# A change to a kernel

A Trainium2 kernel in raw Bass. Each change is traced through the code before it is run; then its result is given, and at the end why.

## The inputs

From the reference program:

~~~python
kernel_name = 'mk_decoder_postln_d2_seqx_r8_653d2b'
~~~

The reference program's inputs, by name, type and shape:

~~~text
x: float32 [4, 256, 256]
ctx_512: float32 [4, 256, 64]
L0_attn_q_a_w: float32 [256, 192]
L0_attn_q_a_ln_w: float32 [192]
L0_attn_q_b_w: float32 [192, 6144]
L0_attn_kv_a_w: float32 [256, 128]
L0_attn_kv_a_ln_w: float32 [64]
L0_attn_kv_b_w: float32 [64, 8192]
L0_attn_o_w: float32 [4096, 256]
L0_xattn_Wq: float32 [64, 64]
L0_xattn_Wk: float32 [64, 64]
L0_xattn_gamma_raw: float32 []
L0_ffn_Wr: float32 [256, 7]
L0_ffn_br: float32 [7]
L0_ffn_gate_bias: float32 [7]
L0_ffn_Wup: float32 [7, 256, 256]
L0_ffn_bup: float32 [7, 256]
L0_ffn_Wgate: float32 [7, 256, 256]
L0_ffn_bgate: float32 [7, 256]
L0_ffn_Wdown: float32 [7, 256, 256]
L0_ffn_bdown: float32 [7, 256]
L0_ffn_Wsu: float32 [256, 256]
L0_ffn_bsu: float32 [256]
L0_ffn_Wsg: float32 [256, 256]
L0_ffn_bsg: float32 [256]
L0_ffn_Wsd: float32 [256, 256]
L0_ffn_bsd: float32 [256]
L1_attn_Wqkv: float32 [256, 768]
L1_attn_bqkv: float32 [768]
L1_attn_Wout: float32 [256, 256]
L1_attn_bout: float32 [256]
L1_xattn_W_k: float32 [64, 64]
L1_xattn_b_k: float32 [64]
L1_xattn_ln_gamma: float32 [256]
L1_xattn_ln_beta: float32 [256]
L1_ffn_w_gate: float32 [1024, 256]
L1_ffn_w_up: float32 [1024, 256]
L1_ffn_w_down: float32 [256, 1024]
~~~

## The kernel

This version passes the check below. Parts that the changes do not touch are left out, as marked.

~~~python
from contextlib import ExitStack
import numpy as np
import concourse.bass as bass
from concourse import mybir
F32 = mybir.dt.float32
F32R = mybir.dt.float32r
U32 = mybir.dt.uint32
I32 = mybir.dt.int32
ALU = mybir.AluOpType
ACT = mybir.ActivationFunctionType
AX = mybir.AxisListType.X
P = 128
B, S, D = 4, 256, 256
T = B * S
NT = T // P
TB = S // P
DC = D // P
HALF = 512
NHALF = T // HALF
TH = HALF // P
CTX = 64
NH, QLR, KVLR, DR, DN, DV = 32, 192, 64, 64, 128, 128
QREST = QLR - P
DQK = DN + DR
GH = 4
NG = NH // GH
NEG = -1.0e30
Q0 = KVLR + DR
TOPK = int(S * 0.3)
ROUNDS = (TOPK - 1) // 8 + 1
E_ROUTED = 7
NE = E_ROUTED + 1
H1, HD1 = 16, 16
HS1 = 32
HEADS_PER_TILE = P // HD1
G1 = H1 // GH
HID = 1024
HT = HID // P
MT = 2
NU = NHALF * HT // MT
LN_EPS = 1e-5
SCALE0 = float(DQK) ** -0.5
SCALE1 = float(HD1) ** -0.5
RSQRT_SEED, NEWTON_STEPS = float(0x5F3759DF), 3
U_EXPERT, U_QKV, U_FFN = NG, NG + NE, NG + NE + 1
N_UNITS = U_FFN + NU
class Pair:
    def __init__(self, hi, lo):
        self.hi, self.lo = hi, lo
    def __getitem__(self, key):
        return Pair(self.hi[key], self.lo[key])
def plain(ap):
    return ap.bitcast(F32)
class Signal:
    def __init__(self, sem, keys):
        self.sem = sem
        self.at = {key: n + 1 for n, key in enumerate(keys)}
    def __getitem__(self, key):
        return self.sem, self.at[key]
class Own:
    def __init__(self, sem):
        self.sem, self.n = sem, 0
    def __call__(self, ins):
        ins.then_inc(self.sem, 1)
        self.n += 1
        return self.sem, self.n
    @property
    def now(self):
        return self.sem, self.n
class Waits:
    def __init__(self, engine):
        self.engine, self.seen = engine, {}
    def wait_ge(self, sem, value):
        if self.seen.get(id(sem), 0) < value:
            self.engine.wait_ge(sem, value)
            self.seen[id(sem)] = value
class Turns:
    def __init__(self):
        self.place, self.before, self.latest = {}, {}, {}
    def take(self, turn, place):
        self.place[turn], self.before[turn] = place, self.latest.get(place)
        self.latest[place] = turn
class Ring:
    def __init__(self, turns, places):
        self.turns, self.places, self.n = turns, places, 0
    def take(self, turn):
        self.turns.take(turn, self.places[self.n % len(self.places)])
        self.n += 1
def attention_group(b, g):
    return [[("q", b, g)], [("qT", b, g)], [("s", b, g, 0)], [("s", b, g, 1), ("norm", b, g, 0)],
            [("norm", b, g, 1), ("pT", b, g, 0)], [("pT", b, g, 1)], [("pv", b, g)], [("out", b, g)]]
def group_weights(g):
    return [[("w_q", g)], [("w_v", g)]]
def learned_adjacency():
    steps = [[("adj_gate",), ("adj_qk", 0)], [("adj_qk", 1)]]
    for b in range(B):
        steps += [[("adj_sim", b)]] + [[("adj_top", b, k)] for k in range(ROUNDS)]
        steps += [[("adj_mask", b, i)] for i in range(TB)] + [[("adj_T", b)]]
    return steps
def after_attention(b):
    return [[("att_stats", b)], [("att_mix", b)], [("mix_norm", b)], [("xT", "experts", b)],
            [("route_gate", b)], [("route_soft", b)], [("route_T", b)], [("route_bias", b)]]
def expert(e, h):
    return [[("e_u", e, h)], [("e_gate", e, h)], [("e_split", e, h)], [("e_down", e, h)]]
def after_experts(h):
    return ([[("exp_stats", h)], [("exp_norm", h)]] + [[]] * (2 * h)
            + [[("xT", "attn1", 2 * h + i)] for i in range(2)])
def project_qkv(b):
    return [[("qkv", b)], [("qkvT", b)]]
def attention1_group(b, g):
    return [[("mask1", b, g)], [], [("s1", b, g, 0)], [("s1", b, g, 1), ("norm1", b, g, 0)],
            [("norm1", b, g, 1), ("pT1", b, g, 0)], [("pT1", b, g, 1)], [("pv1", b, g)], [("out1", b, g)]]
def bilinear(b):
    parts = [("xT", "bilinear", b)], [("bi_kv", b)], [("bi_sim", b)]
    middle = [sum(parts, [])] if b == B - 1 else list(parts)
    return ([[("bi_stats", b)], [("bi_norm", b)]] + middle
            + [[("sim_stats", b)], [("sim_norm", b)], [("sim_max", b)], [("sim_exp", b)], [("sim_mix", b)],
               [("ffn_norm", b)], [("xT", "ffn", b)]])
def ffn(h, m):
    return [[("f_up", h, m)], [("f_split", h, m)], [("f_down", h, m)]]
def after_ffn(h):
    return [[("out_stats", h)], [("out_norm", h)]]
# ... lines 123 to 134 left out
    def run(steps):
        for step in steps:
            while not all(n in done for n in needs.get(step, ())):
                advance()
            plan.append(step)
            done.add(step)
            if step in follow:
                background.append(list(follow[step]))
    def advance():
        for task in list(background):
            if task:
                run(task.pop(0))
            else:
                background.remove(task)
# ... lines 149 to 188 left out
PLAN = make_plan()
def stages(*names):
    return [step for step in PLAN if step[0] in names]
def build(nc, a, out_dram):
    with ExitStack() as ctx:
        write_program(nc, ctx, a, out_dram)
def write_program(nc, ctx, a, out_dram):
    def room(side="left"):
        stack = ctx.enter_context(ExitStack())
        def sb(name, shape, dt=F32):
            return stack.enter_context(nc.sbuf_tensor(name, shape, dt, side=side))
        return stack, sb
    def several(sb, name, n, shape, dt=F32):
        return [sb(f"{name}{i}", shape, dt) for i in range(n)]
    def pair(sb, name, shape):
        return Pair(sb(name + "_hi", shape, F32R), sb(name + "_lo", shape, F32R))
    def pairs(sb, name, n, shape):
        return [pair(sb, f"{name}{i}", shape) for i in range(n)]
    bank = [ctx.enter_context(nc.psum_tensor(f"bank{i}", [P, 512], F32)) for i in range(8)]
# ... lines 208 to 214 left out
    qaT = xT_pair
# ... lines 216 to 222 left out
    RAW, SPLIT = GH * (QLR + 2 * KVLR + D) + 2 * GH * DR, 3 * DC * D
# ... lines 224 to 240 left out
    w_out1 = sb("w_out1", [P, G1, D])
# ... lines 242 to 264 left out
    low = sb("low", [P, NT, Q0 + QLR + QREST])
# ... lines 266 to 278 left out
    v_tok = several(sb, "v_tok", 2, [P, TB, H1, HS1])
# ... lines 280 to 366 left out
    def signal(name, keys):
        names.append(name)
        return Signal(ctx.enter_context(nc.semaphore(name)), list(keys))
    def keys(name, *tails):
        every = [tuple(k) for n, *k in PLAN if n == name]
        for tail in tails:
            every = [k + (t,) for k in every for t in tail]
        return every
    def heads(name):
        return [(b, g, 2 * half + i) for n, b, g, half in stages(name) for i in range(2)]
# ... lines 377 to 381 left out
    q_ready = signal("q_ready", keys("q", range(TB)))
# ... lines 383 to 406 left out
    f_down_ready = signal("f_down_ready", keys("f_down"))
    low_even = signal("low_even", range(0, NT, 2))
    q_scaled = signal("q_scaled", range(NT))
    lowT_hi = signal("lowT_hi", [k for h in range(NHALF) for k in ((h, 0), (h, 1), (h, "key"))])
    rot_hi = signal("rot_hi", keys("w_q"))
    abs_hi = signal("abs_hi", keys("w_q"))
    vo_hi = signal("vo_hi", keys("w_v"))
    q_lat = signal("q_lat", keys("q", range(TB)))
# ... lines 415 to 454 left out
    for step in PLAN:
        split_order += ["router"] if step[0] == "router_in" else splits.get(step, [])
    split_hi = signal("split_hi", split_order)
    split_lo = signal("split_lo", split_order)
    low_odd = signal("low_odd", range(1, NT, 2))
    squared = signal("squared", range(NT))
    low_rsqrt = signal("low_rsqrt", range(NHALF))
    key_lat = signal("key_lat", range(NT))
    qaT_lo = signal("qaT_lo", [(h, c) for h in range(NHALF) for c in range(2)])
    rot_rest = signal("rot_rest", keys("w_q"))
    abs_rest = signal("abs_rest", keys("w_q"))
    vo_lo = signal("vo_lo", keys("w_v"))
    rope_parts = signal("rope_parts", keys("q", range(TB)))
    top = signal("top", [k + (r,) for k in heads("s") for r in range(2)])
    inverse = signal("inverse", heads("norm"))
    ctx_lo = signal("ctx_lo", keys("pv"))
    y_added = signal("y_added", keys("out"))
    adj_masked = signal("adj_masked", keys("adj_mask"))
    adj_done = signal("adj_done", keys("adj_T"))
    kv_tok_done = signal("kv_tok_done", [0])
    xT_lo = signal("xT_lo", [k for k in keys("xT") if k[0] != "bilinear"])
    seeded = signal("seeded", [s for s in PLAN if s in in_stat.place and s[0] != "down" and s != ("out_stats", 1)])
    x_normed = signal("x_normed", [(n, b) for n, *k in stages("att_mix", "mix_norm", "exp_norm", "bi_norm", "sim_norm",
                                                              "ffn_norm", "out_norm")
                                   for b in ([2 * k[0], 2 * k[0] + 1] if n in ("exp_norm", "out_norm") else k)])
    route_added = signal("route_added", keys("route_gate"))
    route_shifted = signal("route_shifted", keys("route_soft"))
    route_probs = signal("route_probs", keys("route_soft"))
    route_T_copied = signal("route_T_copied", keys("route_T"))
    route_done = signal("route_done", keys("route_bias"))
    e_u_lo = signal("e_u_lo", keys("e_u", range(DC)))
    e_g_lo = signal("e_g_lo", keys("e_split", range(DC)))
    e_added = signal("e_added", keys("e_down", range(TH)))
    qk_biased = signal("qk_biased", keys("qkv", range(TB)))
    qk_sin = signal("qk_sin", keys("qkv", range(TB)))
    v_biased = signal("v_biased", keys("qkv"))
    top1 = signal("top1", [k + (r,) for k in heads("s1") for r in range(2)])
    inverse1 = signal("inverse1", heads("norm1"))
    normed1_dve = signal("normed1_dve", heads("norm1"))
    y1_added = signal("y1_added", range(B))
    bi_max = signal("bi_max", keys("sim_max"))
    f_mult = signal("f_mult", keys("f_up"))
    f_g_lo = signal("f_g_lo", keys("f_split"))
    y2_added = signal("y2_added", [(h, i) for h in range(NHALF) for i in range(2)])
    key_rot = signal("key_rot", range(NHALF))
    q_twice = signal("q_twice", range(NT))
    rot_lo = signal("rot_lo", keys("w_q"))
    q_rot = signal("q_rot", keys("q", range(TB)))
    normed = signal("normed", heads("norm"))
    newton = signal("newton", [k for k in seeded.at])
    zeroed = signal("zeroed", ["w_out1", "router", "v_tok"])
    gated = signal("gated", keys("e_gate", range(DC)))
    qk_roped = signal("qk_roped", keys("qkv", range(TB)))
    masked_q = signal("masked_q", keys("mask1"))
    normed1 = signal("normed1", heads("norm1"))
    ln_scaled = signal("ln_scaled", keys("sim_norm"))
    own_dve, own_pool = (ctx.enter_context(nc.semaphore(n)) for n in ("own_dve", "own_pool"))
    names += ["own_dve", "own_pool"]
    def dma_semaphore(name):
        names.append(name)
        return ctx.enter_context(nc.semaphore(name))
    loaded = {n: dma_semaphore(f"loaded_{n}") for n in
              ("xT", "low", "const", "identity", "x", "ctx", "xattn", "attn1", "router")}
    raw_loaded = [[dma_semaphore(f"raw{i}_{part}") for part in "ab"] for i in range(2)]
    stored = [dma_semaphore(f"stored{b}") for b in range(B)]
    N_LOADS = {"xT": 1, "low": 2, "const": 4, "identity": 1, "x": 1, "ctx": 1, "xattn": 6, "attn1": 7 + GH, "router": 10}
    def landed(name):
        return loaded[name], 16 * N_LOADS[name]
    UNIT_LOADS = [(5, 2)] * NG + [(3, 0)] * NE + [(1, 0)] + [(3, 0)] * NU
    def raw_landed(n, part=0):
        return raw_loaded[n % 2][part], 16 * sum(UNIT_LOADS[m][part] for m in range(n % 2, n + 1, 2))
    def group_raw(g):
        t = w_raw[g % 2]
        cuts = np.cumsum([0, GH * QLR, GH * KVLR, 2 * GH * DR, GH * KVLR, GH * D])
        nope, k_lat, rot, v_lat, o = (t[:, int(m):int(n)] for m, n in zip(cuts[:-1], cuts[1:]))
        return (nope.rearrange("p (h q) -> p h q", h=GH), k_lat.rearrange("p (h d) -> p h d", h=GH),
                rot.rearrange("p (c h d) -> p c h d", c=2, h=GH), v_lat.rearrange("p (h d) -> p h d", h=GH),
                o.rearrange("p (h n) -> p h n", h=GH))
    N_Q = 2 * GH * P
    def group_q(g):
        w = w_split[g % 2]
        return Pair(*(t[:, 0:N_Q].rearrange("p (c h d) -> p c h d", c=2, h=GH) for t in (w.hi, w.lo)))
    def group_out(g):
        w = w_split[g % 2]
        return Pair(*(t[:, N_Q:].rearrange("p (j n) -> p j n", n=D) for t in (w.hi, w.lo)))
    def expert_view(t):
        return t[:, 0:SPLIT].rearrange("p (i c n) -> p i c n", i=3, c=DC)
    def expert_w(e):
        w = w_split[(U_EXPERT + e) % 2]
        return Pair(expert_view(w.hi), expert_view(w.lo))
    def qkv_view(t):
        return t[:, 0:SPLIT].rearrange("p (c n) -> p c n", c=DC)
    def qkv_w():
        w = w_split[U_QKV % 2]
        return Pair(qkv_view(w.hi), qkv_view(w.lo))
    N_GU = 2 * DC * MT * P
    def ffn_view(t):
        return (t[:, 0:N_GU].rearrange("p (i c n) -> p i c n", i=2, c=DC),
                t[:, N_GU:N_GU + MT * D].rearrange("p (m n) -> p m n", n=D))
    def ffn_w(u):
        w = w_split[(U_FFN + u) % 2]
        return [Pair(hi, lo) for hi, lo in zip(ffn_view(w.hi), ffn_view(w.lo))]
    def split_part(unit, i):
        raw, w = w_raw[unit % 2], w_split[unit % 2]
        if unit < U_QKV:
            return expert_view(raw)[:, i, :, :], Pair(expert_view(w.hi)[:, i, :, :], expert_view(w.lo)[:, i, :, :])
        if unit == U_QKV:
            return qkv_view(raw), Pair(qkv_view(w.hi), qkv_view(w.lo))
        views = [ffn_view(t) for t in (raw, w.hi, w.lo)]
        src, hi, lo = (v[0][:, i, :, :] if i < 2 else v[1] for v in views)
        return src, Pair(hi, lo)
    def split_room(unit, i):
        if unit < U_EXPERT + 2:
            g = NG - 2 + unit - U_EXPERT
            return [q_ready[B - 1, g, TB - 1] if i < 2 else out_ready[B - 1, g]]
        if unit < U_QKV:
            e = unit - U_EXPERT - 2
# ... lines 572 to 578 left out
    def batch_tiles(b):
        return range(TB * b, TB * b + TB)
    def cols(b):
        return slice(b * S, (b + 1) * S)
    def bank_left(turn):
# ... lines 584 to 586 left out
        return {
            "qaT": lambda: qaT_lo[tuple(k)], "keyT": lambda: lowT_hi[k[0], "key"],
            "absorb": lambda: abs_rest[tuple(k)], "vo": lambda: vo_lo[tuple(k)],
            "q": lambda: qT_copied[tuple(k)], "s": lambda: top[(*k, 1)], "pT": lambda: pT_copied[tuple(k)],
# ... lines 591 to 607 left out
    def bank_of(turn):
        return bank[banks.place[turn]]
    def bank_free(turn):
        before = banks.before[turn]
        return [] if before is None else [bank_left(before)]
    def probs_free(turn):
        before = in_probs.before[turn]
        if before is None:
            return []
        name, *k = before
        return {
            "s": lambda: [pT_ready[tuple(k)]], "s1": lambda: [pT1_ready[tuple(k)]],
            "e_u": lambda: [e_u_lo[tuple(k)], gated[tuple(k)]], "e_gate": lambda: [e_g_lo[tuple(k)]],
            "qk": lambda: [qkvT_ready[tuple(k)]], "f_up": lambda: [f_g_lo[tuple(k)]],
        }[name]()
    def probsT_free(turn):
        before = in_probsT.before[turn]
        if before is None:
            return []
        name, *k = before
        return [pv_ready[tuple(k)] if name == "pT" else pv1_ready[tuple(k)] if name == "pT1" else qk_roped[k[0], TB - 1]]
    def soft_free(turn):
        before = in_soft.before[turn]
        if before is None:
            return []
        return [normed[before[1:]] if before[0] == "s" else normed1[before[1:]]]
    def xT_room(tag, b):
        if tag == "experts":
            return q_ready[b, NG - 1, TB - 1]
        if tag == "attn1":
            return e_u_ready[NE - 1, b // 2, DC - 1]
        return v_ready[b,]
# ... lines 640 to 642 left out
        def __init__(self, n, every):
            self.n, self.every = n, list(every)
            self.at = {k: i for i, k in enumerate(self.every)}
        def place(self, *k):
            return self.at[k] % self.n
        def free(self, signal, *k, tail=()):
            i = self.at[k] - self.n
            return [] if i < 0 else [signal[self.every[i] + tail]]
# ... lines 651 to 656 left out
    def tensor_program(t):
        w = Waits(t)
        def mm(out, lhsT, rhs, start=True, stop=True, shared=False):
            return t.matmul(out, lhsT, rhs, start=start, stop=stop, skip_group_check=shared)
        def mm3(out, lhsT, rhs, start=True, stop=True, shared=False):
            mm(out, lhsT.hi, rhs.hi, start, False, shared)
            mm(out, lhsT.hi, rhs.lo, False, False, shared)
            return mm(out, lhsT.lo, rhs.hi, False, stop, shared)
        def mm3_chunks(out, terms):
            for c, (lhsT, rhs) in enumerate(terms):
                last = mm3(out, lhsT, rhs, c == 0, c == len(terms) - 1)
            return last
        def transpose(out, in_):
            rows = in_.shape[0]
            return t.transpose(out, in_, ident[0:rows, 0:rows])
        def wait_bank(turn):
            for s in bank_free(turn):
                w.wait_ge(*s)
            return bank_of(turn)
        for name, *k in PLAN:
            if name == "down":
                h, = k
                for tile in tiles_of[h]:
                    w.wait_ge(*landed("xT"))
                    w.wait_ge(*landed("low"))
                    out = wait_bank(("low", tile))[:, 0:Q0 + QLR]
                    mm(out, xT[:, 0, tile * P:(tile + 1) * P], w_down0[:, 0, :], True, False)
                    mm(out, xT[:, 1, tile * P:(tile + 1) * P], w_down0[:, 1, :], False, True).then_inc(low_ready.sem, 1)
            elif name == "down_T":
                w.wait_ge(*landed("identity"))
                for h in range(NHALF):
                    for c in range(2):
                        out = wait_bank(("qaT", h, c))
                        for i, tile in enumerate(tiles_of[h]):
                            w.wait_ge(*q_scaled[tile])
                            w.wait_ge(*q_twice[tile])
                            ins = transpose(out[:, i * P:(i + 1) * P], low[:, tile, Q0 + c * P:Q0 + (c + 1) * P])
                        ins.then_inc(lowT_ready.sem, 1)
                    w.wait_ge(*key_rot[h])
                    out = wait_bank(("keyT", h))
                    for i, tile in enumerate(tiles_of[h]):
                        w.wait_ge(*key_lat[tile])
                        ins = transpose(out[:, i * P:(i + 1) * P], key_tok[:, tile, :])
                    ins.then_inc(lowT_ready.sem, 1)
            elif name == "w_q":
                g, = k
                nope, k_lat, _, _, _ = group_raw(g)
                w.wait_ge(*raw_landed(g, 0))
                out = wait_bank(("absorb", g))[:, :].rearrange("p (c h d) -> p c h d", c=2, h=GH)
                for i in range(GH):
                    mm(out[:, 0, i, :], nope[:, i, 0:P], k_lat[:, i, :])
                    for at in (0, QREST):
                        ins = mm(out[at:at + QREST, 1, i, :], nope[:, i, P:], k_lat[:, i, :], shared=True)
                ins.then_inc(absorbed.sem, 1)
            elif name == "w_v":
                g, = k
                _, _, _, v_lat, o = group_raw(g)
                w.wait_ge(*raw_landed(g, 1))
                out = wait_bank(("vo", g))
                for i in range(GH):
                    ins = mm(out[i % 2 * KVLR:(i % 2 + 1) * KVLR, i // 2 * D:(i // 2 + 1) * D],
                             v_lat[:, i, :], o[:, i, :], shared=True)
                ins.then_inc(vo_ready.sem, 1)
            elif name == "q":
                b, g = k
                w_q = group_q(g)
                w.wait_ge(*rot_lo[g,])
                w.wait_ge(*rot_rest[g,])
                w.wait_ge(*abs_rest[g,])
                w.wait_ge(*qaT_lo[NHALF - 1, 1])
                for i, tile in enumerate(batch_tiles(b)):
                    out = wait_bank(("q", b, g, i))[:, :]
                    at = slice(tile * P, (tile + 1) * P)
                    mm3(out, qaT[:, 0, at], w_q[:, 0, :, :], True, False)
                    mm(out, qaT.hi[:, 1, at], w_q.hi[:, 1, :, :], False, False)
                    mm(out, qaT.lo[0:QREST, 1, at], w_q.hi[0:QREST, 1, :, :], False, True).then_inc(q_ready.sem, 1)
            elif name == "qT":
                b, g = k
                for i in range(TB):
                    w.wait_ge(*q_lat[b, g, i])
                    w.wait_ge(*q_rot[b, g, i])
                    src = q_tok[q_tok_place(b, g, i)]
                    for h in range(GH):
                        ins = transpose(bank_of(("q", b, g, i))[:, h * P:(h + 1) * P], src[:, h, :])
                    ins.then_inc(qT_ready.sem, 1)
            elif name == "s":
                b, g, half = k
                w.wait_ge(*qT_copied[b, g, TB - 1])
                w.wait_ge(*lowT_hi[NHALF - 1, "key"])
                q, keys_b = qT[qT_place(b, g)], keyT[:, cols(b)]
                for h in (2 * half, 2 * half + 1):
                    out = wait_bank(("s", b, g, h))
                    mm(out[:, 0:S], q[:, h, P:S], keys_b)
                    mm(out[:, S:S + P], q[:, h, 0:P], keys_b[:, 0:P]).then_inc(scored.sem, 1)
            elif name == "pT":
                b, g, half = k
                for h in (2 * half, 2 * half + 1):
                    p = probs[in_probs.place["s", b, g, h]]
                    w.wait_ge(*normed[b, g, h])
                    out = wait_bank(("pT", b, g, h))
                    transpose(out[:, 0:P], p[:, S:S + P])
                    transpose(out[:, P:2 * P], p[:, 0:P])
                    transpose(out[:, 2 * P:3 * P], p[:, P:S]).then_inc(pT_ready.sem, 1)
            elif name == "pv":
                b, g = k
                t0, t1 = batch_tiles(b)
                w.wait_ge(*key_lat[NT - 1])
                bank_pv = wait_bank(("pv", b, g))
                for h in range(GH):
                    out = bank_pv[h % 2 * KVLR:(h % 2 + 1) * KVLR, h // 2 * S:(h // 2 + 1) * S]
                    p = probsT[in_probsT.place["pT", b, g, h]]
                    w.wait_ge(*pT_copied[b, g, h])
                    mm(out, key_tok[:, t0, 0:KVLR], p[:, 0:S], True, False, True)
                    mm(out[:, P:S], key_tok[:, t1, 0:KVLR], p[:, S:S + P], False, True, True).then_inc(pv_ready.sem, 1)
            elif name == "out":
                b, g = k
# ... lines 773 to 780 left out
            elif name == "adj_qk":
# ... lines 782 to 784 left out
                for h in range(NHALF):
                    out = wait_bank(("adj_qk", i, h))[0:CTX, :]
                    mm(out, w_qk_x[:, i, :], ctxT[:, h * HALF:(h + 1) * HALF]).then_inc(adj_qk_ready.sem, 1)
            elif name == "adj_sim":
                b, = k
                w.wait_ge(*adj_qk_copied[1, NHALF - 1])
                for i, tile in enumerate(batch_tiles(b)):
                    out = wait_bank(("adj_sim", b, i))[:, 0:S]
                    mm(out, qk_x[:, 0, tile * P:(tile + 1) * P], qk_x[:, 1, cols(b)]).then_inc(sim_ready.sem, 1)
            elif name == "adj_T":
                b, = k
# ... lines 796 to 802 left out
            elif name == "ctx_tok":
                w.wait_ge(*landed("xattn"))
                w.wait_ge(*landed("ctx"))
                out = wait_bank(("ctx_tok",))[:, :].rearrange("p (t d) -> p t d", d=CTX)
                for tile in range(NT):
                    ins = mm(out[:, tile, :], ctxT[:, tile * P:(tile + 1) * P], w_kv_x[:, :])
                ins.then_inc(ctx_ready.sem, 1)
            elif name == "ctx_T":
                for h in range(NHALF):
                    out = wait_bank(("ctx_T", h))[0:CTX, :]
                    mm(out, w_kv_x[:, :], ctxT[:, h * HALF:(h + 1) * HALF]).then_inc(ctx_ready.sem, 1)
            elif name == "xT":
                tag, b = k
# ... lines 816 to 822 left out
            elif name == "route_gate":
                b, = k
                w.wait_ge(*split_lo["router"])
                w.wait_ge(*xT_lo["experts", b])
                out = wait_bank(("route_gate", b))[:, 0:TB * NE].rearrange("p (t e) -> p t e", e=NE)
# ... lines 828 to 838 left out
            elif name == "route_bias":
                b, = k
                w.wait_ge(*route_T_copied[b,])
                w.wait_ge(*landed("router"))
                out = wait_bank(("route_bias", b))
                for i in range(TB):
                    ins = mm(out[:, i * D:(i + 1) * D], probs_eT[b % 2][:, i * P:(i + 1) * P], b_down[:, :])
                ins.then_inc(route_ready.sem, 1)
            elif name == "e_u":
# ... lines 848 to 978 left out
    def scalar_program(s):
        w = Waits(s)
        def copy(out, in_, **kw):
            return s.activation(out, in_, ACT.Copy, **kw)
        for step in PLAN:
# ... lines 984 to 988 left out
                        copy(low[:, tile, 0:Q0 + QLR], bank_of(("low", tile))[:, 0:Q0 + QLR]).then_inc(low_even.sem, 1)
            elif name == "down_scale":
# ... lines 991 to 993 left out
                for i, tile in enumerate(tiles_of[h]):
                    w.wait_ge(*q_twice[tile])
                    q = low[:, tile, Q0:Q0 + QLR]
                    copy(q, q, scale=r[:, i:i + 1]).then_inc(q_scaled.sem, 1)
            elif name == "down_T":
                w.wait_ge(*landed("const"))
                for h in range(NHALF):
                    at = slice(h * HALF, (h + 1) * HALF)
                    for c in range(2):
                        w.wait_ge(*lowT_ready[h, c])
                        copy(qaT.hi[:, c, at], bank_of(("qaT", h, c))[:, :], scale=q_ln[:, c:c + 1]).then_inc(lowT_hi.sem, 1)
                    w.wait_ge(*lowT_ready[h, "key"])
                    copy(keyT[:, at], bank_of(("keyT", h))[:, :]).then_inc(lowT_hi.sem, 1)
            elif name == "w_q":
# ... lines 1008 to 1011 left out
                if g >= 2:
                    w.wait_ge(*out_ready[B - 1, g - 2])
                copy(w_q.hi[:, :, :, KVLR:], rot).then_inc(rot_hi.sem, 1)
                w.wait_ge(*absorbed[g,])
                out = bank_of(("absorb", g))[:, :].rearrange("p (c h d) -> p c h d", c=2, h=GH)
                copy(w_q.hi[:, :, :, 0:KVLR], out).then_inc(abs_hi.sem, 1)
            elif name == "w_v":
                g, = k
                w.wait_ge(*vo_ready[g,])
                copy(group_out(g).hi, bank_of(("vo", g))[:, :].rearrange("p (j n) -> p j n", n=D)).then_inc(vo_hi.sem, 1)
            elif name == "q":
                b, g = k
                for i in range(TB):
                    dst = q_tok[q_tok_place(b, g, i)]
                    src = bank_of(("q", b, g, i))[:, :].rearrange("p (h d) -> p h d", d=P)
                    w.wait_ge(*q_ready[b, g, i])
                    w.wait_ge(*rope_parts[b, g, i])
                    for free in q_tok_turns.free(qT_ready, b, g, i):
# ... lines 1030 to 1096 left out
            elif name == "router_in":
                w.wait_ge(*landed("router"))
                copy(w_router.hi[:, :, :], w_router_in[:, :, :]).then_inc(split_hi.sem, 1)
            elif name == "route_soft":
# ... lines 1101 to 1197 left out
    def vector_program(v):
        w, own = Waits(v), Own(own_dve)
        def ts(out, in0, s1, s2, op0, op1=None):
            if op1 is None:
                return v.tensor_scalar(out, in0, s1, None, op0)
            return v.tensor_scalar(out, in0, s1, s2, op0, op1)
        def tt(out, in0, in1, op):
            return v.tensor_tensor(out, in0, in1, op)
        def stt(out, in0, s, in1, op0, op1):
            return v.scalar_tensor_tensor(out=out, in0=in0, scalar=s, in1=in1, op0=op0, op1=op1)
        def seed(ve, r, src, eps):
            own(ts(ve, src, eps, None, ALU.add))
            w.wait_ge(*own.now)
            own(ts(r.bitcast(I32), ve.bitcast(I32), 1, None, ALU.logical_shift_right))
            w.wait_ge(*own.now)
            return ts(r.bitcast(I32), r.bitcast(I32), -1.0, RSQRT_SEED, ALU.mult, ALU.add)
        def newton_steps(ve, r, s):
            for _ in range(NEWTON_STEPS):
                w.wait_ge(*own.now)
                own(stt(s, r, -0.5, r, ALU.mult, ALU.mult))
                w.wait_ge(*own.now)
                own(tt(s, s, ve, ALU.mult))
                w.wait_ge(*own.now)
                last = stt(r, s, 1.5, r, ALU.add, ALU.mult)
                if _ < NEWTON_STEPS - 1:
                    own(last)
            return last
# ... lines 1225 to 1241 left out
        def normalise(step, tiles):
            place = in_stat.place[step]
            if step in seeded.at:
                w.wait_ge(*newton[step])
            else:
                w.wait_ge(*own.now)
            for i, (dst, src) in enumerate(tiles):
                ins = ts(dst, src, bn[place][:, i, 6:7], stat[place][:, 1, i:i + 1], ALU.subtract, ALU.mult)
                if i % TB == TB - 1:
                    ins.then_inc(x_normed.sem, 1)
        def maxima(name, b, g, h):
            regions, scale, sig, ready = ((SCORES0, SCALE0, top, scored) if name == "s" else (SCORES1, SCALE1, top1, scored1))
            p, st = probs[in_probs.place[name, b, g, h]], soft[in_soft.place[name, b, g, h]]
            w.wait_ge(*ready[b, g, h])
            for free in probs_free((name, b, g, h)) + soft_free((name, b, g, h)):
                w.wait_ge(*free)
            for r, (at, mask) in enumerate(regions):
                v.tensor_tensor_reduce(out=p[:, at], in0=bank_of((name, b, g, h))[:, at], in1=mask, scale=-scale,
                                       scalar=3.0e38, op0=ALU.add, op1=ALU.min,
                                       accum_out=st[:, 0, r:r + 1]).then_inc(sig.sem, 1)
        def batch_rows(t, b):
            return t[:, TB * b:TB * b + TB, :]
        def two(t):
            return t[:, :].rearrange("p (t d) -> p t d", d=D)
        rows_of_sim, gate_ready = {}, []
        for step in PLAN:
# ... lines 1268 to 1274 left out
                                      bank_of(("low", tile))[:, 0:Q0 + QLR]).then_inc(low_odd.sem, 1)
# ... lines 1276 to 1299 left out
            elif name == "down_T":
                for h in range(NHALF):
                    at = slice(h * HALF, (h + 1) * HALF)
                    for c in range(2):
                        n = (P, QREST)[c]
                        w.wait_ge(*lowT_hi[h, c])
                        stt(qaT.lo[0:n, c, at], bank_of(("qaT", h, c))[0:n, :], q_ln[0:n, c:c + 1],
                            plain(qaT.hi[0:n, c, at]), ALU.mult, ALU.subtract).then_inc(qaT_lo.sem, 1)
            elif name == "w_q":
                g, = k
# ... lines 1310 to 1312 left out
                twice = w_q.hi[QREST:, 1, :, KVLR:]
                tt(twice, rot[QREST:, 1, :, :], plain(twice), ALU.subtract).then_inc(rot_rest.sem, 1)
                out = bank_of(("absorb", g))[:, :].rearrange("p (c h d) -> p c h d", c=2, h=GH)
                w.wait_ge(*abs_hi[g,])
                tt(w_q.lo[:, 0, :, 0:KVLR], out[:, 0, :, :], plain(w_q.hi[:, 0, :, 0:KVLR]), ALU.subtract)
                twice = w_q.hi[QREST:, 1, :, 0:KVLR]
                tt(twice, out[QREST:, 1, :, :], plain(twice), ALU.subtract).then_inc(abs_rest.sem, 1)
            elif name == "w_v":
                g, = k
# ... lines 1322 to 1325 left out
            elif name == "q":
                b, g = k
                for i in range(TB):
# ... lines 1329 to 1332 left out
                    sin_hi = rope0[:, i, 1, hd:DR].unsqueeze(1).to_broadcast([P, GH, hd])
                    w.wait_ge(*q_ready[b, g, i])
                    for free in rope_turns.free(q_rot, b, g, i):
                        w.wait_ge(*free)
# ... lines 1337 to 1406 left out
            elif name == "ctx_tok":
                w.wait_ge(*ctx_ready["tok"])
                w.wait_ge(*landed("xattn"))
                tt(kv_tok[:, :, :], bank_of(("ctx_tok",))[:, :].rearrange("p (t d) -> p t d", d=CTX),
                   kv_bias_row[:, :].unsqueeze(1).to_broadcast([P, NT, CTX]), ALU.add).then_inc(kv_tok_done.sem, 1)
            elif name == "xT":
                tag, b = k
                if tag != "bilinear":
                    w.wait_ge(*xT_hi[tag, b])
                    tt(xT_pair.lo[:, :, cols(b)], bank_of(("xT", tag, b))[:, :].rearrange("p (c s) -> p c s", s=S),
                       plain(xT_pair.hi[:, :, cols(b)]), ALU.subtract).then_inc(xT_lo.sem, 1)
            elif name == "att_stats":
                b, = k
# ... lines 1420 to 1436 left out
            elif name == "route_gate":
# ... lines 1438 to 1441 left out
                w.wait_ge(*route_ready[step])
                w.wait_ge(*landed("router"))
                if b >= 3:
                    w.wait_ge(*route_probs[b - 3,])
# ... lines 1446 to 1525 left out
            elif name == "qkv":
# ... lines 1527 to 1543 left out
                w.wait_ge(*v_ready[b,])
                w.wait_ge(*zeroed["v_tok"])
                if b >= 2:
                    w.wait_ge(*pv1_ready[b - 2, G1 - 1, GH - 1])
# ... lines 1548 to 1601 left out
            elif name == "f_split":
                h, m = k
                w.wait_ge(*f_g_hi[h, m])
                tt(g1_pair[m % 2].lo[:, :], probs[in_probs.place["f_up", h, m]][:, :], plain(g1_pair[m % 2].hi[:, :]),
                   ALU.subtract).then_inc(f_g_lo.sem, 1)
            elif name == "f_down":
# ... lines 1608 to 1622 left out
    def pool_program(g_):
        w, own = Waits(g_), Own(own_pool)
        def ts(out, in0, s1, s2, op0, op1):
            return g_.tensor_scalar(out, in0, s1, s2, op0, op1)
        def tt(out, in0, in1, op):
            return g_.tensor_tensor(out, in0, in1, op)
        def newton_steps(step):
            place, n = in_stat.place[step], len(tiles_of[0]) if step[0] in ("exp_stats", "out_stats") else TB
            ve, r, s_ = (stat[place][:, j, 0:n] for j in range(3))
            w.wait_ge(*seeded[step])
            for i in range(NEWTON_STEPS):
                own(tt(s_, r, r, ALU.mult))
                w.wait_ge(*own.now)
                own(tt(s_, s_, ve, ALU.mult))
                w.wait_ge(*own.now)
                own(ts(s_, s_, -0.5, 1.5, ALU.mult, ALU.add))
                w.wait_ge(*own.now)
                if i < NEWTON_STEPS - 1:
                    own(tt(r, r, s_, ALU.mult))
                    w.wait_ge(*own.now)
                else:
                    tt(r, r, s_, ALU.mult).then_inc(newton.sem, 1)
        for step in PLAN:
            name, *k = step
            if name == "down":
                h, = k
                tiles = tiles_of[h]
                for tile in tiles:
                    w.wait_ge(*(low_odd if tile % 2 else low_even)[tile])
                w.wait_ge(*landed("const"))
                at, hd = slice(tiles[0], tiles[0] + TH), DR // 2
                rot = low[:, at, KVLR:Q0].rearrange("p (b t) d -> p b t d", t=TB)
                cos_part, sin_part = (rope_tmp[:, i, at, :].rearrange("p (b t) d -> p b t d", t=TB) for i in range(2))
                row = [[rope0[:, :, j, lo_:hi_].unsqueeze(1).to_broadcast([P, TH // TB, TB, hi_ - lo_])
                        for lo_, hi_ in ((0, DR), (0, hd), (hd, DR))] for j in range(2)]
                own(tt(cos_part, rot, row[0][0], ALU.mult))
                own(tt(sin_part[:, :, :, 0:hd], rot[:, :, :, hd:DR], row[1][1], ALU.mult))
                own(tt(sin_part[:, :, :, hd:DR], rot[:, :, :, 0:hd], row[1][2], ALU.mult))
                w.wait_ge(*own.now)
                tt(key_tok[:, at, KVLR:].rearrange("p (b t) d -> p b t d", t=TB), cos_part, sin_part,
                   ALU.add).then_inc(key_rot.sem, 1)
            elif name == "down_scale":
                h, = k
                r = stat[in_stat.place["down", h]][:, 1, :]
                w.wait_ge(*low_rsqrt[h])
                for i, tile in enumerate(tiles_of[h]):
                    ts(low[:, tile, Q0 + QLR:], low[:, tile, Q0 + P:Q0 + QLR], r[:, i:i + 1], 1.0, ALU.mult,
                       ALU.mult).then_inc(q_twice.sem, 1)
            elif name == "down_T":
                g_.memset(w_out1[:, :, :], 0.0).then_inc(zeroed.sem, 1)
            elif name == "w_q":
                g, = k
                _, _, rot, _, _ = group_raw(g)
                w_q = group_q(g)
                w.wait_ge(*rot_hi[g,])
                tt(w_q.lo[:, 0, :, KVLR:], rot[:, 0, :, :], plain(w_q.hi[:, 0, :, KVLR:]), ALU.subtract).then_inc(rot_lo.sem, 1)
            elif name == "q":
                b, g = k
                for i in range(TB):
                    rp = rope_buf[rope_turns.place(b, g, i)]
                    w.wait_ge(*rope_parts[b, g, i])
                    for free in q_tok_turns.free(qT_ready, b, g, i):
                        w.wait_ge(*free)
                    tt(q_tok[q_tok_place(b, g, i)][:, :, KVLR:], rp[:, 0, :, :], rp[:, 1, :, :], ALU.add).then_inc(q_rot.sem, 1)
            elif name == "norm":
                b, g, half = k
                for h in (2 * half, 2 * half + 1):
                    p, st = probs[in_probs.place["s", b, g, h]], soft[in_soft.place["s", b, g, h]]
                    w.wait_ge(*inverse[b, g, h])
                    for r, (at, _) in enumerate(SCORES0):
                        ins = ts(p[:, at], p[:, at], st[:, 2, r:r + 1], 1.0, ALU.mult, ALU.mult)
                    ins.then_inc(normed.sem, 1)
            elif name == "norm1":
                b, g, half = k
                for h in (2 * half, 2 * half + 1):
                    p, st = probs[in_probs.place["s1", b, g, h]], soft[in_soft.place["s1", b, g, h]]
                    w.wait_ge(*inverse1[b, g, h])
                    ts(p[:, S:2 * S], p[:, S:2 * S], st[:, 2, 1:2], 1.0, ALU.mult, ALU.mult).then_inc(normed1.sem, 1)
            elif name == "router_in":
                own(g_.memset(w_router_in[:, :, :], 0.0))
                g_.memset(router_rows[:, :, :], 0.0).then_inc(zeroed.sem, 1)
                w.wait_ge(*split_hi["router"])
                tt(w_router.lo[:, :, :], w_router_in[:, :, :], plain(w_router.hi[:, :, :]), ALU.subtract).then_inc(split_lo.sem, 1)
            elif name == "e_gate":
                e, h = k
                for j in range(DC):
                    sl, u = probs[in_probs.place["e_gate", e, h, j]], probs[in_probs.place["e_u", e, h, j]]
                    w.wait_ge(*e_silu[e, h, j])
                    w.wait_ge(*e_u_copied[e, h, j])
                    tt(sl[:, :], sl[:, :], u[:, :], ALU.mult).then_inc(gated.sem, 1)
            elif name == "qkv":
                b, = k
                if b == 0:
                    w.wait_ge(*x_normed["exp_norm", 0])
                    g_.memset(v_tok[0][...], 0.0)
                    g_.memset(v_tok[1][...], 0.0).then_inc(zeroed.sem, 1)
                r0, r1 = (probsT[in_probsT.place[n, b]][:, :].rearrange("p (h d) -> p h d", d=HD1) for n in ("cos", "sin"))
                for i in range(TB):
# ... lines 1721 to 1748 left out
            for unit, i in splits.get(step, ()):
                src, dst = split_part(unit, i)
                w.wait_ge(*split_hi[unit, i])
                for free in split_room(unit, i):
                    w.wait_ge(*free)
                tt(dst.lo, src, plain(dst.hi), ALU.subtract).then_inc(split_lo.sem, 1)
    def sync_program(q):
        w = Waits(q)
        def load(name, pairs):
            for dst, src in pairs:
                q.dma_start(dst, src).then_inc(loaded[name], 16)
        def load_unit(n):
            part_a, part_b = raw_loaded[n % 2]
            if n < U_EXPERT:
# ... lines 1763 to 1766 left out
                q.dma_start(rot[:, 0, :, :], a["w_rot"][0:P, h, :]).then_inc(part_a, 16)
                for at in (0, QREST):
                    q.dma_start(rot[at:at + QREST, 1, :, :], a["w_rot"][P:QLR, h, :]).then_inc(part_a, 16)
                q.dma_start(v_lat, a["w_v_latT"][:, h, :]).then_inc(part_b, 16)
                q.dma_start(o, a["w_o"][:, h, :]).then_inc(part_b, 16)
# ... lines 1772 to 1801 left out
        for step in PLAN:
            name, *k = step
            if name == "down_T":
                w.wait_ge(*zeroed["w_out1"])
                src = a["L1_attn_Wout"].rearrange("(g j r) n -> j r g n", j=GH, r=HD1)
                load("attn1", [(b_qkv[:, :], a["L1_attn_bqkv"].partition_broadcast(P)),
# ... lines 1808 to 1819 left out
            elif name == "router_in":
                w.wait_ge(*zeroed["router"])
                load("router", [(w_router_in[:, :, 0:E_ROUTED], a["L0_ffn_Wr"].rearrange("(c p) n -> p c n", p=P)),
                                (router_rows[:, 0, 0:E_ROUTED], a["L0_ffn_br"].partition_broadcast(P)),
# ... lines 1824 to 1847 left out
def rope_table(n, dim):
    inv = (1.0 / np.float32(10000.0) ** (np.arange(0, dim, 2, dtype=np.float32) / np.float32(dim))).astype(np.float32)
    angle = np.arange(n, dtype=np.float32)[:, None] * inv
    cos, sin = np.cos(angle).astype(np.float32), np.sin(angle).astype(np.float32)
    return np.stack([np.concatenate([cos, cos], 1), np.concatenate([-sin, sin], 1)], 1)
# ... lines 1853 to 1857 left out
    def by_tile(t):
        return np.ascontiguousarray(t.reshape(TB, P, *t.shape[1:]).swapaxes(0, 1))
# ... lines 1860 to 1868 left out
def layouts(w):
    q_b = w["L0_attn_q_b_w"].reshape(QLR, NH, DQK)
    kv_b = w["L0_attn_kv_b_w"].reshape(KVLR, NH, DN + DV)
    out = {
# ... lines 1873 to 1880 left out
        "q_ln": np.stack([w["L0_attn_q_a_ln_w"][0:P], np.tile(w["L0_attn_q_a_ln_w"][P:QLR], 2)], 1),
# ... lines 1882 to 1901 left out
def kernel(**inputs):
# ... lines 1903 to 1908 left out
    aps = {k: nc.dram_tensor("in_" + k, v.shape, mybir.dt.from_np(v.dtype), kind="ExternalInput").ap()
           for k, v in arrays.items()}
    out = nc.dram_tensor("out", (B, S, D), F32, kind="ExternalOutput").ap()
# ... lines 1912 to 1915 left out
~~~

## The check

Each version is built for the chip and then run in the instruction-level simulator with its race detector on. The run must end, and the outputs must be finite and agree with the reference within bounds. A version can fail by a data race, a semaphore race, a deadlock, NaN or inf, wrong values, a read of memory that it has not written, or a refusal by the build. The simulator fills memory that was never written with NaN and refuses most reads of bytes that still belong to an earlier tile.

## Change 1, to the kernel above

~~~diff
--- before.py
+++ after.py
@@ -502,7 +502,7 @@
     q_rot = signal("q_rot", keys("q", range(TB)))
     normed = signal("normed", heads("norm"))
     newton = signal("newton", [k for k in seeded.at])
-    zeroed = signal("zeroed", ["w_out1", "router", "v_tok"])
+    zeroed = signal("zeroed", ["qaT", "w_out1", "router", "v_tok"])
     gated = signal("gated", keys("e_gate", range(DC)))
     qk_roped = signal("qk_roped", keys("qkv", range(TB)))
     masked_q = signal("masked_q", keys("mask1"))
@@ -724,12 +724,13 @@
                 w.wait_ge(*rot_rest[g,])
                 w.wait_ge(*abs_rest[g,])
                 w.wait_ge(*qaT_lo[NHALF - 1, 1])
+                w.wait_ge(*zeroed["qaT"])
                 for i, tile in enumerate(batch_tiles(b)):
                     out = wait_bank(("q", b, g, i))[:, :]
                     at = slice(tile * P, (tile + 1) * P)
                     mm3(out, qaT[:, 0, at], w_q[:, 0, :, :], True, False)
                     mm(out, qaT.hi[:, 1, at], w_q.hi[:, 1, :, :], False, False)
-                    mm(out, qaT.lo[0:QREST, 1, at], w_q.hi[0:QREST, 1, :, :], False, True).then_inc(q_ready.sem, 1)
+                    mm(out, qaT.lo[:, 1, at], w_q.hi[:, 1, :, :], False, True).then_inc(q_ready.sem, 1)
             elif name == "qT":
                 b, g = k
                 for i in range(TB):
@@ -1669,6 +1670,7 @@
                     ts(low[:, tile, Q0 + QLR:], low[:, tile, Q0 + P:Q0 + QLR], r[:, i:i + 1], 1.0, ALU.mult,
                        ALU.mult).then_inc(q_twice.sem, 1)
             elif name == "down_T":
+                g_.memset(qaT.lo[QREST:, 1, :], 0.0).then_inc(zeroed.sem, 1)
                 g_.memset(w_out1[:, :, :], 0.0).then_inc(zeroed.sem, 1)
             elif name == "w_q":
                 g, = k
~~~

### Trace

1. The diff, hunk by hunk.
   - Signals: `zeroed` gets "qaT" as its first key, so the targets become qaT 1, w_out1 2, router 3, v_tok 4.
   - Tensor `q`: a new wait on `zeroed["qaT"]`. The last matmul widens from partitions 0:64 to 0:128 of `qaT.lo[:, 1, at]` and `w_q.hi[:, 1, :, :]`.
   - Pool `down_T`: a new memset of `qaT.lo[QREST:, 1, :]`, partitions 64 to 127, 1024 columns, with one increment. It stands before the `w_out1` memset.

2. Semaphore counts. Pool increments `zeroed` at the qaT memset (1), the w_out1 memset (2), the `router_rows` memset (3) and the second v_tok memset (4). The key list has the same order, provided the plan visits down_T, router_in, qkv, as the old list already required. Printed waits use keys: sync waits 2 before attn1 and 3 before router, and vector waits 4 for v_tok. Could sync's wait for 2 be met too early? Only Pool increments, with one step per memset, and the Trainium skill calls the GpSimd queue strict FIFO (TensorE page). Eight-core completion joins each instruction's increment to all its partitions. Nothing else counts on this semaphore, so target 2 still covers the w_out1 write.

3. Who fills the widened lo operand? Vector writes `qaT.lo[0:n, c, at]` with `n = (P, QREST)[c]`: for c=1, partitions 0:64, h=0 columns 0:512, h=1 columns 512:1024. Partitions 64:128 of plane 1 had no writer for this use. The memset covers all 1024 columns of exactly those partitions. For b=0, i=0 the matmul reads columns 0:128; for b=1, i=1 (tile 3) 384:512; for b=3, i=1 (tile 7) 896:1024. Each is covered by vector plus Pool. `qaT_lo[NHALF - 1, 1]` covers the vector half and `zeroed["qaT"]` the Pool half. The two writes share no partition.

4. Is `w_q.hi[64:, 1]` written before use? The preceding matmul already reads all its partitions. `rot_rest` covers columns KVLR on and `abs_rest` covers 0:KVLR; both are waited on. Those rows hold finite weight remainders, so multiplying by zero adds 64 zero terms.

5. Does the arithmetic remain right? Upper rows of `qaT.hi` duplicate the 64 query rows, and the second matmul forms hi times weight remainder there. The third must add only lo times weight hi from rows 0:64. With upper lo rows zero it does. Output shape, 512 fp32 columns in one bank, start/stop flags and q_ready count are unchanged. K=128 on both operands is within the array.

6. Could the memset destroy live data? `qaT = xT_pair`; lines 208 to 214, which may place `xT`, are left out. Suppose even that `xT` lies on those bytes. Pool's `down` steps wait on `low_even` or `low_odd` for every tile of the half, and the copies behind them drain matmul outputs from `xT`. With h=0 and h=1 both visited before down_T, all eight down projections have finished reading. The plan order itself is hidden, but `down_T` in tensor needs all eight q_scaled values, consistent with this.

7. The other end: `xT_pair.lo` is rewritten for experts, bytes overlapping the memset. `xT_room("experts", b)` is `q_ready[b, NG - 1, TB - 1]`, whose matmul follows the `zeroed["qaT"]` wait. Vector's rewrite further follows `xT_hi`. The waiting line in the xT evacuation is partly unseen, but the transpose itself comes later on TensorE, so the memset precedes the rewrite. The wider read is in the same q_ready instruction, so its release is unchanged.

8. Deadlock? The new tensor wait needs Pool at down_T. Pool reaches it through low copies and `low_rsqrt`, none of which depends on a q matmul. Pool does not wait in down_T itself. The w_out1 memset starts one memset later; no cycle follows.

9. Is the new operand legal? It is SBUF, starts at partition 64 and has a 4-byte element, so alignment holds and no PSUM is touched. Its dtype is F32R, while the printed Pool memsets write F32 tensors. Pool does write F32R in `tt(w_q.lo...)`, but a memset to F32R is a different instruction; the Trainium skill does not say whether it is accepted. Zero is exactly representable. This remains the open risk of a refusal.

10. Weighing: counts, coverage, ordering and values all close. The riskiest access is the matmul read of `qaT.lo[64:, 1, at]`, closed by `w.wait_ge(*zeroed["qaT"])`. The residual doubt is the F32R memset at build. The forecast is a pass.

Verdict before the run: it passes the check (chance of passing: 73 in 100).

### Result

The version was refused by the build.

~~~text
AssertionError: memset: ap has dtype dt.float32r, which MEMSET cannot write (the compiler back end fails NEFF generation with NCC_IXCG864, an ISA check); memset a float32 bitcast of the access pattern instead, ap.bitcast(dt.float32), which fills it with the constant's float32 bits (a float32r matmul truncates the low 12 mantissa bits of whatever the tile holds)
  line 1914, in kernel: build(nc, aps, out)
  line 194, in build: write_program(nc, ctx, a, out_dram)
  line 1849, in write_program: block.gpsimd(pool_program)
  line 1673, in pool_program: g_.memset(qaT.lo[QREST:, 1, :], 0.0).then_inc(zeroed.sem, 1)
~~~

## Trying a fix

Step 9 names this refusal: the message's dt.float32r operand is `qaT.lo[QREST:, 1, :]` in line 1673, which MEMSET cannot write. The same memset must see float32 bytes, through `plain`; the matmul still reads float32r zeros. No other printed memset takes a float32r operand.

~~~diff
--- before.py
+++ after.py
@@ -1671,5 +1671,5 @@
                        ALU.mult).then_inc(q_twice.sem, 1)
             elif name == "down_T":
-                g_.memset(qaT.lo[QREST:, 1, :], 0.0).then_inc(zeroed.sem, 1)
+                g_.memset(plain(qaT.lo[QREST:, 1, :]), 0.0).then_inc(zeroed.sem, 1)
                 g_.memset(w_out1[:, :, :], 0.0).then_inc(zeroed.sem, 1)
             elif name == "w_q":
~~~

`plain` casts the slice to F32, the form the message asks for, over the same bytes and with the same increment. Zero bits survive the float32r truncation. The counts of `zeroed`, the wait in `q` and the space stay as they were. What remains is a fault the refusal hid, such as a race of the memset with an earlier use of those bytes in left-out lines; the `low` waits make that unlikely. Chance of passing: 88 in 100.

The patched version failed with a data race.

~~~text
RaceCondition: Serialization hazard (Pool instruction with Q7 core 4 writing SBUF partitions 64-79 then Pool instruction with Q7 core 0 writing SBUF partitions 64-79): the earlier instruction is Pool instruction #22 and engine Pool is only synchronized with Pool instructions through #16 when the current instruction issues; two Q7 cores both reading, or both writing, the same 16 SBUF partitions at the same time can corrupt data and hang the Pool engine (seen on trn2 hardware). Make the Pool engine wait for the earlier instruction's completion before it issues the current one.
Earlier instruction:
[cut]
~~~

### A second try, on top of the first

The run shows the float32r fault gone and a second one, hidden by the refusal. Q7 cores are counted from the operand's start partition. The memset starts at partition QREST = 64, so core 0 writes 64-79; the full-height Pool instructions before it give those to core 4. Pool's `down_T` has no wait, so #22, likely a `q_twice` write of `down_scale`, may still run when only #16 is known finished. The text is cut after "Earlier instruction:". The `w_out1` memset behind it makes the same clash in reverse. The patch must keep each 16 partitions with one core. A memset of all 128 partitions of plane 1 does so against both neighbours without Pool waits. Vector then has to wait for it before writing rows 0:64.

~~~diff
--- before.py
+++ after.py
@@ -1304,4 +1304,5 @@
                     for c in range(2):
                         n = (P, QREST)[c]
+                        w.wait_ge(*zeroed["qaT"])
                         w.wait_ge(*lowT_hi[h, c])
                         stt(qaT.lo[0:n, c, at], bank_of(("qaT", h, c))[0:n, :], q_ln[0:n, c:c + 1],
@@ -1671,5 +1672,5 @@
                        ALU.mult).then_inc(q_twice.sem, 1)
             elif name == "down_T":
-                g_.memset(plain(qaT.lo[QREST:, 1, :]), 0.0).then_inc(zeroed.sem, 1)
+                g_.memset(plain(qaT.lo[:, 1, :]), 0.0).then_inc(zeroed.sem, 1)
                 g_.memset(w_out1[:, :, :], 0.0).then_inc(zeroed.sem, 1)
             elif name == "w_q":
~~~

Both Pool memsets now start at partition 0, so core 4 alone serves 64-79. Vector's new wait orders its writes of rows 0:64 after the zeros, and rows 64:128 stay zero. Counts and space do not change. Pool reaches the memset without needing Vector's `down_T`, so no cycle forms. The new risk is an earlier use of rows 0:64 in left-out lines; Pool's waits on all `low` copies and `low_rsqrt` make it small. Chance of passing: 88 in 100.

The patched version passed the check.

The pass confirms that the float32r refusal and the Pool race are both gone; no run was made on a chip. The patch cures the fault. "The patch must keep each 16 partitions with one core" overstates: the message also allows a Pool wait. The patch orders a little more than it must: Vector waits before `c == 0` too, where only plane 1 needs it. The zeros in rows 0:64 have no use as values; they are written so that the memset starts at partition 0, and Vector overwrites them. That #22 is a `q_twice` write was a guess. That no earlier use of rows 0:64 in the left-out lines is harmed rests on the passing run, not on printed lines.

## Why change 1 failed

The first rule is the message's own: MEMSET cannot write float32r, and a float32 bitcast can be filled. Before the change, the printed Pool memsets took their output access patterns without touching a `Pair`.

The second rule is in the Trainium skill's GPSIMD page: consecutive Pool instructions are no barrier between Q7 cores. Cores are counted from the operand's start partition, so two Pool operands with different start partitions can put two cores on one block of 16. The printed Pool neighbours, the `down_scale` operations and the `w_out1` memset, start at partition 0, which gives each block the same core every time.

On a chip. The build refuses this version, so no program exists and nothing reaches a chip.

The trace in hindsight. Step 9 met the place of the refusal and did not settle it. It saw that the operand is F32R, that the other printed Pool memsets write F32 tensors, and that `tt(w_q.lo...)` is a different instruction. It called the dtype an open risk, and step 10 forecast a pass over it. Step 10 also says that ordering closes, which is false: no wait separates the memset from the Pool instructions around it. That zero is exact answers a question of values, not of whether the instruction may be encoded.

No step found the second fault. Step 9 noted that the operand starts at partition 64, but used it only for alignment. Step 2 took "strict FIFO" as enough for the semaphore count and did not ask which Q7 core serves which partitions. Steps 6 and 7 looked for clashes over the bytes of `qaT.lo`, while this hazard is over partitions, whatever the bytes. Comparing the start partition of the new memset with those of the Pool instructions on both sides would have shown it.

To carry over. When a change adds a Pool memset, trace the output tensor to its declared dtype, since MEMSET cannot write float32r, and a float32 bitcast can be filled. Then compare its start partition with those of the outputs of the Pool instructions before and after it: where they differ and the partitions overlap, two Q7 cores can write the same 16 partitions at once unless a wait or an explicit drain separates the instructions. For Pool instructions that read, compare the inputs in the same way.
